# A change to a kernel

A Trainium2 kernel in raw Bass. Each change is traced through the code before it is run; then its result is given, and at the end why.

## The inputs

From the reference program:

~~~python
kernel_name = 'mk_adj_preln_d2_adj_r2_6bee4f'
~~~

The reference program's inputs, by name, type and shape:

~~~text
x: float32 [16, 512, 256]
adj: int32 [16, 512, 512]
L0_gnn_W1: float32 [256, 512]
L0_gnn_att_src1: float32 [4, 128]
L0_gnn_att_dst1: float32 [4, 128]
L0_gnn_b1: float32 [512]
L0_gnn_W2: float32 [512, 256]
L0_gnn_att_src2: float32 [1, 256]
L0_gnn_att_dst2: float32 [1, 256]
L0_gnn_b2: float32 [256]
L1_gnn_W: float32 [256, 256]
L1_gnn_a: float32 [512, 1]
~~~

## The kernel

This version passes the check below. Parts that the changes do not touch are left out, as marked.

~~~python
from contextlib import ExitStack
from typing import NamedTuple
import concourse.bass as bass
from concourse import mybir
P = 128
F32 = mybir.dt.float32
F32R = mybir.dt.float32r
BF16 = mybir.dt.bfloat16
I32 = mybir.dt.int32
ALU = mybir.AluOpType
ACT = mybir.ActivationFunctionType
AX = mybir.AxisListType
BATCHES = 16
NODES = 512
DIM = 256
HEADS = 4
HEAD_DIM = 128
WIDE = HEADS * HEAD_DIM
NC = NODES // P
KC = DIM // P
EPS = 1e-5
SETTLED = {"after": 1, "front": 10, "back": 12, "tail": 2}
SLOPE = 0.2
FALL = 1.0 - SLOPE
GRAPHS = {"after": -1, "front": 0, "back": 1, "tail": 2}
class Graph(NamedTuple):
    n: object
    half: object
    slot: int
# ... lines 30 to 32 left out
        self.looped = even is not None
# ... lines 34 to 40 left out
        self.after, self.front, self.back, self.tail = graph(-1), graph(0), graph(1), graph(2)
# ... lines 42 to 47 left out
class Ring:
    def __init__(self, *order):
        self.order = order
        self.of = {g: sum(c for _, graph, c in order if graph == g) for g in GRAPHS}
        assert sum(self.of.values()) % 2 == 0
    def before(self, s):
        n = count_before(s, self.of)
        return n, (self.of["after"] + self.of["back"]) % 2 if s.looped else n % 2
    def use(self, s, name, i=0):
        at = i
        for what, graph, count in self.order:
            if what == name:
                break
            if s.has(graph):
                at += count
        base, odd = self.before(s)
        return base + at, (odd + at) % 2
    def last(self, s, back):
        base, odd = self.before(s)
        return base - back, (odd + back) % 2
def older(use):
    return not isinstance(use, int) or use >= 2
TURN = Ring(("elu3", "back", 1), ("mask", "front", 2), ("elu0", "front", 1),
            ("hn2", "back", KC), ("elu1", "front", 1), ("hn1", "after", KC), ("elu2", "front", 1))
# ... lines 72 to 77 stand in the diff
def steps(engine, step):
    for t in range(-1, 2):
        step(Step(t))
    with engine.Fori(0, (BATCHES - 4) // 2) as i:
        for t in range(2):
            step(Step(t, i))
    for t in range(BATCHES - 2, BATCHES + 2):
        step(Step(t))
def gat_block(nc, x, adj, W1, src1, dst1, b1, W2, src2, dst2, b2, W3, a3, out):
    with ExitStack() as ctx:
        def sb(name, shape, dt=F32):
            return ctx.enter_context(nc.sbuf_tensor(name, shape, dt))
        def bank(name):
            return ctx.enter_context(nc.psum_tensor(name, [P, 512], F32))
        def sem(name):
            return ctx.enter_context(nc.semaphore(name))
        ident = sb("ident", [P, P])
# ... lines 95 to 110 stand in the diff
        count = [sb(f"count{s}", [P, NC]) for s in range(2)]
        keep = sb("keep", [P, NC])
        empty = sb("empty", [P, NC])
        class Norm:
            def __init__(self, name):
                self.halves = sb(f"halves_{name}", [P, NC, 6])
                self.stats = sb(f"stats_{name}", [P, NC, 2])
# ... lines 118 to 124 stand in the diff
                self.heads = heads
# ... lines 126 to 143 stand in the diff
        rz1 = sb("rz1", [P, 2 * HEADS, 2])
# ... lines 145 to 159 stand in the diff
        turn_b = [bank(f"turn{i}") for i in range(2)]
        proj_b = [bank(f"proj{i}") for i in range(2)]
        sums_b = [bank(f"sums{i}") for i in range(2)]
        rows_b = [bank(f"rows{i}") for i in range(2)]
# ... lines 164 to 175 stand in the diff
        mask_made = sem("mask_made")
        xb_made = sem("xb_made")
        var_made = [sem(f"var_made{i}") for i in range(2)]
# ... lines 179 to 184 stand in the diff
        prob_full = [sem(f"prob_full{i}") for i in range(3)]
        cols_made = [sem(f"cols_made{i}") for i in range(3)]
        diag_made = [sem(f"diag_made{i}") for i in range(3)]
        q_made = [sem(f"q_made{i}") for i in range(2)]
        split_made = [sem(f"split_made{i}") for i in range(3)]
        r_made = [sem(f"r_made{i}") for i in range(2)]
        y1_made = sem("y1_made")
        y2_made = sem("y2_made")
        y3_made = sem("y3_made")
        ez_made = sem("ez_made")
        elu_made = sem("elu_made")
        low_row_made = sem("low_row_made")
        expo_made = sem("expo_made")
        e3_made = sem("e3_made")
        rz3_made = sem("rz3_made")
        small_made = sem("small_made")
        out_made = sem("out_made")
        x_v = x.rearrange("b (c p) d -> b p c d", p=P)
        adj_v = adj.rearrange("b (c p) d -> b p c d", p=P)
        out_v = out.rearrange("b (c p) d -> b p c d", p=P)
        def spread(row):
            return row.to_broadcast([P, row.shape[1]])
        block = ctx.enter_context(nc.Block())
        @block.sync
# ... lines 209 to 248 stand in the diff
            nc.gpsimd.memset(half_power[:], -0.5)
            nc.gpsimd.memset(eps[:], EPS)
            nc.gpsimd.memset(ident[:], 0.0).then_inc(pool_settled, 1)
# ... lines 252 to 254 left out
                                    pattern=[[-1, P]], channel_multiplier=1).then_inc(pool_consts, 1)
            for lift in (0, 32):
                nc.gpsimd.affine_select(out=pick_f, in_=pick_f, compare_op=ALU.not_equal, fill=1.0, base=-lift,
# ... lines 258 to 263 stand in the diff
                                        ).then_inc(eps_added[which], 1)
# ... lines 265 to 271 stand in the diff
                        g, at = h // 2, h % 2 * HEAD_DIM
                        nc.gpsimd.tensor_tensor(
# ... lines 274 to 279 stand in the diff
                    if s.looped or s.tail.n > 0:
                        pool.wait_ge(out_stored, s.tail.n * 16)
                    nc.gpsimd.tensor_tensor(o[:], small[:], xb[s.tail.slot][:], ALU.add).then_inc(out_made, 1)
                if s.front:
                    if s.tail:
                        pool.wait_ge(out_made, s.tail.n + 1)
                    if not s.looped and s.t == 0:
                        pool.wait_ge(w_loaded, 16 * 8)
                    pool.wait_ge(x_loaded[s.front.slot], s.front.half * 16 + 16)
# ... lines 289 to 298 stand in the diff
            def from_proj(s, name, i, dst):
# ... lines 300 to 314 stand in the diff
                act.wait_ge(rows_free, use + 1)
                nc.scalar.activation(sc.r[:], sc.rel[:], ACT.Exp, scale=FALL)
                nc.scalar.activation(low, sc.rel[:], ACT.Exp, scale=SLOPE).then_inc(r_made[which], 1)
            def elu_exp(h, use):
# ... lines 319 to 328 stand in the diff
                nc.scalar.activation(small[:, 2 * a:2 * a + 2, :], sums_b[b][:].rearrange("p (c f) -> p c f", c=2),
                                     ACT.Copy, scale=SLOPE).then_inc(small_made, 1)
            def mask_turned(s, j):
                use, b = TURN.use(s, "mask", j)
                act.wait_ge(turn_full, use + 1)
                for k in range(2):
                    c = 2 * j + k
                    last = nc.scalar.activation(maskT[s.front.slot][:, c, :],
                                                turn_b[b][:].bitcast(BF16)[:, k * NODES:(k + 1) * NODES], ACT.Copy,
                                                accum_out=count[s.front.slot][:, c:c + 1])
# ... lines 339 to 348 stand in the diff
            def step(s):
                if s.front:
                    if s.looped or s.t != 0:
                        act.wait_ge(y1_made, s.front.n * HEADS)
                    proj1(s, 0)
                if s.tail:
                    use, b = ROWS.use(s, "q3")
                    act.wait_ge(rows_full, use + 1)
                    nc.scalar.activation(low_row[:], rows_b[b][:], ACT.Copy, scale=SLOPE).then_inc(low_row_made, 1)
# ... lines 358 to 385 left out
                if s.back:
                    from_proj(s, "proj2", 3, xl2[:, 3, :])
                if s.front:
                    mask_turned(s, 0)
                    mask_turned(s, 1)
                if s.back:
                    q_row(s, "2", 1, sc2)
# ... lines 393 to 403 stand in the diff
                    elu_exp(0, SUMS.use(s, "head0", 1)[0])
                    elu_turned(s, 0)
                    elu_exp(1, SUMS.use(s, "head1", 1)[0])
                if s.back:
                    relu_turned(s, "hn2", norm2)
                if s.front:
                    elu_turned(s, 1)
                if s.back:
                    for c in range(NC):
                        from_proj(s, "proj3", c, xl3[:, c, :])
                if s.front:
                    elu_exp(2, SUMS.use(s, "head2", 1)[0])
                if s.after:
                    relu_turned(s, "hn1", norm1)
                if s.front:
# ... lines 419 to 424 stand in the diff
            settled = [0]
            def settle(instruction):
                settled[0] = settled[0] + 1
                instruction.then_inc(dve_settled, 1)
                dve.wait_ge(dve_settled, settled[0])
            nc.vector.memset(minus_one[:], -1.0)
            nc.vector.memset(ones[:], 1.0)
            for sc in (sc1, sc2, sc3):
                nc.vector.memset(sc.cols[:], 0.0)
                nc.vector.memset(sc.diag[:], 0.0)
                nc.vector.memset(sc.split[:].bitcast(F32), 0.0)
            dve.wait_ge(pool_consts, 1)
            nc.vector.tensor_copy(ident_b[:], ident[:])
            prepared = [0]
            def weights_settle(instruction):
# ... lines 440 to 465 stand in the diff
                    last = nc.vector.bn_stats(norm.halves[:, c, :], src[:, c, :])
                settle(last)
            def moments(which, norm):
                for c in range(NC):
                    last = nc.vector.bn_aggr(norm.stats[:, c, :], norm.halves[:, c, :])
                last.then_inc(var_made[which], 1)
            def normalise(b, which, norm, src):
                dve.wait_ge(rstd_made[which], b.n + 1)
                for c in range(NC):
                    last = nc.vector.tensor_scalar(norm.out[:, c, :], src[:, c, :], norm.stats[:, c, 0:1],
                                                   norm.rstd[:, c:c + 1], ALU.subtract, ALU.mult)
                last.then_inc(hn_made[which], 1)
            def rows_of(s, b, name, which, sc):
                use, k = ROWS.use(s, "rows" + name)
                dve.wait_ge(rows_full, use + 1)
                h = sc.heads
# ... lines 482 to 504 stand in the diff
                dve.wait_ge(rows_full, use + 1)
                h = sc.heads
                nc.vector.tensor_tensor(sc.rel[:], sc.cols[:, :, 0:h],
                                        rows_b[k][:, None, 0:h].to_broadcast([P, NC, h]), ALU.add
                                        ).then_inc(rows_free, 1)
            def weights(s, b, name, i, which, sc, into, chunks=range(NC)):
                row, k = ROWS.use(s, name)
                if chunks[0] == 0:
                    dve.wait_ge(rows_full, row + 1)
# ... lines 514 to 518 left out
                if chunks[-1] == NC - 1:
                    nc.vector.engine_nop().then_inc(rows_free, 1)
            def head_weights(s, h, chunks=range(NC)):
                weights(s, s.front, f"q1_{h}", h, 0, sc1, prob1[h % 2], chunks)
            def head_out(h, uses):
                for a, (use, k) in enumerate(uses):
# ... lines 525 to 527 left out
                    for c in range(2):
                        last = nc.vector.scalar_tensor_tensor(
                            out=z1[h % 2][:, 2 * a + c, :], in0=S[:, c, 0:HEAD_DIM], scalar=rz1[:, 2 * h + a, c:c + 1],
                            in1=bias1[:, h * HEAD_DIM:(h + 1) * HEAD_DIM], op0=ALU.mult, op1=ALU.add)
                    last.then_inc(sums_free, 1)
            def elu_out(s, b, h):
                dve.wait_ge(ez_made, b.n * HEADS + (h + 1))
                if h == 2:
                    use, _ = TURN.use(s, "elu0")
                    dve.wait_ge(turn_full, use + 1)
                nc.vector.scalar_tensor_tensor(out=elu[h % 2][:], in0=ez[h % 2][:], scalar=1.0, in1=z1[h % 2][:],
                                               op0=ALU.min, op1=ALU.max).then_inc(elu_made, 1)
            def layer_out(s, c):
                use, k = SUMS.use(s, "sum2", c)
                dve.wait_ge(sums_full, use + 1)
                settle(nc.vector.reciprocal(rz2[:, c:c + 1], sums_b[k][:, DIM:DIM + 1]))
                if c == 0:
                    dve.wait_ge(xb_made, s.back.n + 1)
                x1 = xb[s.back.slot][:, c, :]
                nc.vector.scalar_tensor_tensor(out=x1, in0=sums_b[k][:, 0:DIM], scalar=rz2[:, c:c + 1],
                                               in1=x1, op0=ALU.mult, op1=ALU.add).then_inc(sums_free, 1)
            def weights3(s, c):
# ... lines 550 to 556 stand in the diff
            def leaky_sums(s, a):
                use, k = SUMS.use(s, "sum3", a)
# ... lines 559 to 562 left out
            def columns(s, name, n, src, sc):
                use, _ = PROJ.use(s, "proj" + name, n - 1)
                dve.wait_ge(proj_free, use + 1)
                if name == "1":
                    for g in range(2):
                        nc.vector.tensor_copy(sc.cols[:, :, 2 * g:2 * g + 2], src[:, :, g, 256:258])
                        last = nc.vector.tensor_copy(sc.cols[:, :, 32 + 2 * g:34 + 2 * g], src[:, :, g, 258:260])
                else:
                    nc.vector.tensor_copy(sc.cols[:, :, 0:1], src[:, :, DIM:DIM + 1])
                    last = nc.vector.tensor_copy(sc.cols[:, :, 32:33], src[:, :, DIM + 1:DIM + 2])
                last.then_inc(cols_made[int(name) - 1], 1)
            def step(s):
# ... lines 575 to 578 left out
                if s.tail:
                    use, k = ROWS.use(s, "shift3")
                    dve.wait_ge(rows_full, use + 1)
                    nc.vector.tensor_scalar(low_col[:], sc3.cols[:, :, 32], rows_b[k][:, 0:1], 0.0,
                                            ALU.subtract, ALU.max).then_inc(rows_free, 1)
                    dve.wait_ge(rows_free, use + 1)
                    nc.vector.tensor_scalar(keep[:], count[s.tail.slot][:], 1.0, None, ALU.min)
                    settle(nc.vector.tensor_scalar(low_col[:], low_col[:], -FALL, None, ALU.mult))
                    settle(nc.vector.tensor_scalar(empty[:], keep[:], -1.0, 1.0, ALU.mult, ALU.add))
                if s.back:
                    head_out(3, [SUMS.last(s, 2), SUMS.last(s, 1)])
                if s.tail:
# ... lines 591 to 597 stand in the diff
                if s.back:
                    elu_out(s, s.back, 3)
# ... lines 600 to 610 left out
                if s.front:
                    use, _ = TURN.use(s, "mask", 1)
                    dve.wait_ge(turn_full, use + 1)
                    for c in range(NC):
                        own = mask[s.front.slot][:, c, c * P:(c + 1) * P]
                        last = nc.vector.tensor_tensor(own, own, ident_b[:], ALU.max)
# ... lines 617 to 619 left out
                if s.after:
                    k = s.after.slot
                    dve.wait_ge(x_loaded[k], s.after.half * 16 + 16)
# ... lines 623 to 657 left out
                if s.back:
                    layer_out(s, 3)
                    use, _ = SUMS.use(s, "sum2", NC - 1)
# ... lines 661 to 668 left out
                if s.back:
                    normalise(s.back, 1, norm2, xb[s.back.slot])
# ... lines 671 to 673 left out
                if s.after:
                    normalise(s.after, 0, norm1, x_in[s.after.slot])
                if s.front:
# ... lines 677 to 684 stand in the diff
                    columns(s, "3", NC, xl3, sc3)
                    rows_of(s, s.back, "3", 2, sc3)
                    split(s.back, 2, sc3)
                assert s.looped or settled[0] - begun == sum(SETTLED[g] for g in SETTLED if s.has(g))
            steps(dve, step)
        @block.tensor
        def _(pe):
            def turn_bank(s, name, i=0):
                use, b = TURN.use(s, name, i)
                if older(use):
                    pe.wait_ge(turn_free, use - 1)
                return turn_b[b]
            def rows_bank(s, name):
# ... lines 698 to 700 left out
                return rows_b[b]
            def turn_nodes(s, b, name, which, norm):
                pe.wait_ge(hn_made[which], b.n + 1)
                for k in range(KC):
                    T = turn_bank(s, name, k)
# ... lines 706 to 718 stand in the diff
                R = rows_bank(s, "rows" + name)
                for c in range(NC):
                    last = nc.tensor.transpose(R[:, c * P:(c + 1) * P], sc.cols[:, c, :], ident[:])
                last.then_inc(rows_full, 1)
            def shift(s, b, name, which, sc):
                pe.wait_ge(diag_made[which], b.n + 1)
                R = rows_bank(s, "shift" + name)
                nc.tensor.matmul(R[:, 0:sc.heads], ones[:], sc.diag[:, 0:sc.heads], start=True, stop=True
                                 ).then_inc(rows_full, 1)
            def spread_row(s, b, name, i, which, sc):
                pe.wait_ge(split_made[which], b.n + 1)
                R = rows_bank(s, name)
                nc.tensor.matmul(R[:], pick[:, i, :], sc.split[:], start=True, stop=True).then_inc(rows_full, 1)
            def weigh(s, name, i, j, per_bank, which, weight, of, n, y, d):
                use, k = SUMS.use(s, name, i)
                if j == 0 and older(use):
                    pe.wait_ge(sums_free, use - 1)
                for c in range(NC):
                    if d == 0:
                        pe.wait_ge(prob_full[which], of + (c + 1))
                    last = nc.tensor.matmul(sums_b[k][:, j * n:(j + 1) * n], weight[:, c, d * P:(d + 1) * P], y(c),
                                            start=(c == 0), stop=(c == NC - 1))
                if j == per_bank - 1:
                    last.then_inc(sums_full, 1)
            def head(s, h, a):
                if a == 0:
                    pe.wait_ge(y1_made, s.front.n * HEADS + (h + 1))
# ... lines 746 to 748 left out
            def turn_elu(s, b, h):
                pe.wait_ge(elu_made, b.n * HEADS + (h + 1))
                T = turn_bank(s, f"elu{h}")
                for c in range(NC):
                    last = nc.tensor.transpose(T[:, c * P:(c + 1) * P], elu[h % 2][:, c, :], ident[:])
# ... lines 754 to 773 stand in the diff
                    proj1(s, 0)
# ... lines 775 to 785 stand in the diff
                        for k in range(2):
                            for c in range(NC):
                                at = k * NODES + c * P
                                last = nc.tensor.transpose(T[:, at:at + P],
                                                           mask[s.front.slot][:, c, (2 * j + k) * P:(2 * j + k + 1) * P],
                                                           ident_b[:])
# ... lines 792 to 801 stand in the diff
                    shift(s, s.front, "1", 0, sc1)
                if s.back:
                    proj2(s, 2)
# ... lines 805 to 808 left out
                if s.tail:
                    pe.wait_ge(y3_made, s.tail.n * NC + NC)
# ... lines 811 to 827 left out
                if s.back:
                    pe.wait_ge(y2_made, s.back.n * NC + NC)
# ... lines 830 to 841 left out
                    head(s, 2, 1)
                if s.back:
# ... lines 844 to 864 stand in the diff
        "L0_gnn_att_src2", "L0_gnn_att_dst2", "L0_gnn_b2", "L1_gnn_W", "L1_gnn_a"]
def kernel(**inputs):
# ... lines 867 to 880 left out
~~~

## The check

Each version is built for the chip and then run in the instruction-level simulator with its race detector on. The run must end, and the outputs must be finite and agree with the reference within bounds. A version can fail by a data race, a semaphore race, a deadlock, NaN or inf, wrong values, a read of memory that it has not written, or a refusal by the build. The simulator fills memory that was never written with NaN and refuses most reads of bytes that still belong to an earlier tile. The race detector takes semaphore waits and drains, with what follows from them, as order. Queue order serves between TensorE's matmuls and transposes, except in the row-tile case below; on another engine it does not order a compute instruction's write after an earlier compute instruction's read, whatever the distance. It also counts as data races, when nothing orders them, two engines on one PSUM bank and 32-partition quadrant, reads included; two matmuls from different row tiles of one tiling mode into one bank and quadrant; and two Pool instructions in which different Q7 cores both read or both write the same 16 partitions, the cores being counted from each operand's start partition. A wait on an engine's compute instruction covers its earlier compute instructions. Most reads of SBUF or PSUM bytes last written under another tensor's name are refused, padding included.

## Change 1, to the kernel above

~~~diff
--- before.py
+++ after.py
@@ -72,6 +72,8 @@
 PROJ = Ring(("proj1", "front", 2 * NC), ("proj2", "back", NC), ("proj3", "back", NC))
 SUMS = Ring(("sum3", "tail", 2), ("head0", "front", 2), ("sum2", "back", NC), ("head1", "front", 2),
             ("head2", "front", 2), ("head3", "front", 2))
+WHOLE = Ring(("elu3", "back", 1), ("elu0", "front", 1), ("hn2", "back", KC), ("elu1", "front", 1),
+             ("hn1", "after", KC), ("elu2", "front", 1))
 ROWS = Ring(("shift3", "tail", 1), ("q3", "tail", 1), ("rows1", "front", 1), ("shift1", "front", 1),
             ("q1_0", "front", 1), ("rows2", "back", 1), ("shift2", "back", 1), ("q2", "back", 1),
             ("q1_1", "front", 1), ("q1_2", "front", 1), ("q1_3", "front", 1), ("rows3", "back", 1))
@@ -95,16 +97,16 @@
         ident_b = sb("ident_b", [P, P], BF16)
         ones = sb("ones", [P, P])
         pick = sb("pick", [P, HEADS, P], F32R)
-        w1 = sb("w1", [P, KC, 2, 260])
-        w2 = sb("w2", [P, NC, DIM + 2])
-        w3 = sb("w3", [P, KC, DIM + 2])
+        w1 = [sb(f"w1_{i}", [P, KC, 2, 260], F32R) for i in range(2)]
+        w2 = [sb(f"w2_{i}", [P, HEADS, DIM + 2], F32R) for i in range(2)]
+        w3 = [sb(f"w3_{i}", [P, KC, DIM + 2], F32R) for i in range(2)]
         bias1 = sb("bias1", [P, WIDE])
         bias2 = sb("bias2", [P, DIM])
         minus_one = sb("minus_one", [P, 1])
         eps = sb("eps", [P, NC])
         half_power = sb("half_power", [P, NC])
         x_in = [sb(f"x_in{s}", [P, NC, DIM]) for s in range(2)]
-        adj_in = [sb(f"adj_in{s}", [P, NC, NODES], I32) for s in range(2)]
+        adj_in = sb("adj_in", [P, NC, NODES], I32)
         xb = [sb(f"xb{s}", [P, NC, DIM]) for s in range(2)]
         mask = [sb(f"mask{s}", [P, NC, NODES], BF16) for s in range(2)]
         maskT = [sb(f"maskT{s}", [P, NC, NODES], BF16) for s in range(2)]
@@ -118,7 +120,7 @@
                 self.var = sb(f"var_{name}", [P, NC])
                 self.rstd = sb(f"rstd_{name}", [P, NC])
                 self.out = sb(f"hn_{name}", [P, NC, DIM])
-                self.T = sb(f"hT_{name}", [P, KC, NODES])
+                self.T = [sb(f"hT_{name}_{i}", [P, KC, NODES], F32R) for i in range(2)]
         norm1, norm2 = Norm("1"), Norm("2")
         class Scores:
             def __init__(self, name, heads):
@@ -126,18 +128,17 @@
                 self.cols = sb(f"cols_{name}", [P, NC, P])
                 self.neg = sb(f"neg_{name}", [P, 1])
                 self.diag = sb(f"diag_{name}", [P, HEADS])
-                self.row = sb(f"row_{name}", [P, NODES])
-                self.q = sb(f"q_{name}", [P, NODES]) if name != "3" else None
+                self.at = {"1": 32, "2": 64, "3": 0}[name]
+                self.split_at = 0 if name == "3" else 32
                 self.split = sb(f"split_{name}", [P, NODES], F32R)
                 self.rel = sb(f"rel_{name}", [P, NC, heads])
                 self.r = sb(f"r_{name}", [P, NC, heads])
+        row = sb("row", [P, NODES])
         sc1, sc2, sc3 = Scores("1", HEADS), Scores("2", 1), Scores("3", 1)
         xl1 = sb("xl1", [P, NC, 2, 260])
         y1 = sb("y1", [P, NC, HEADS, HEAD_DIM + 1])
         xl2 = sb("xl2", [P, NC, DIM + 2])
-        y2 = sb("y2", [P, NC, DIM + 1])
         xl3 = sb("xl3", [P, NC, DIM + 2])
-        y3 = sb("y3", [P, NC, DIM])
         prob1 = [sb(f"prob1_{s}", [P, NC, NODES]) for s in range(2)]
         prob2 = sb("prob2", [P, NC, NODES])
         prob3 = sb("prob3", [P, NC, NODES])
@@ -145,15 +146,19 @@
         z1 = [sb(f"z1_{s}", [P, NC, HEAD_DIM]) for s in range(2)]
         ez = [sb(f"ez_{s}", [P, NC, HEAD_DIM]) for s in range(2)]
         elu = [sb(f"elu_{s}", [P, NC, HEAD_DIM]) for s in range(2)]
-        h2T = sb("h2T", [P, HEADS, NODES])
+        h2T = [sb(f"h2T_{i}", [P, HEADS, NODES], F32R) for i in range(2)]
+        whole = [sb(f"whole{i}", [P, NODES]) for i in range(2)]
         rz2 = sb("rz2", [P, NC])
         low_row = sb("low_row", [P, NODES])
         low_col = sb("low_col", [P, NC])
-        expo = sb("expo", [P, NC, NODES])
         z3 = sb("z3", [P, NC])
         rz3 = sb("rz3", [P, NC])
         small = sb("small", [P, NC, DIM])
         o = sb("o", [P, NC, DIM])
+        w1_whole = prob2[:].rearrange("p c n -> p (c n)")[:, 0:KC * 520].rearrange("p (k g f) -> p k g f", k=KC, g=2)
+        w2_whole = prob1[1][:].rearrange("p c n -> p (c n)")[:, 0:HEADS * (DIM + 2)].rearrange("p (k f) -> p k f", k=HEADS)
+        w3_whole = prob1[1][:].rearrange("p c n -> p (c n)")[:, HEADS * (DIM + 2):(HEADS + KC) * (DIM + 2)
+                                                            ].rearrange("p (k f) -> p k f", k=KC)
         att1 = o[:].rearrange("p c f -> p (c f)").rearrange("p (t n) -> p t n", t=2)
         att2, att3 = small[:, 0:2, :], small[:, 2:4, :]
         pick_f = low_row[:].rearrange("p (h m) -> p h m", h=HEADS)
@@ -164,12 +169,14 @@
         w1_loaded = sem("w1_loaded")
         w_loaded = sem("w_loaded")
         x_loaded = [sem(f"x_loaded{s}") for s in range(2)]
-        adj_loaded = [sem(f"adj_loaded{s}") for s in range(2)]
+        adj_loaded = sem("adj_loaded")
         out_stored = sem("out_stored")
         pool_consts = sem("pool_consts")
         w1_ready = sem("w1_ready")
         w_ready = sem("w_ready")
         w_settled = sem("w_settled")
+        hi_made = sem("hi_made")
+        features_split = sem("features_split")
         dve_settled = sem("dve_settled")
         pool_settled = sem("pool_settled")
         eps_added = [sem(f"eps_added{i}") for i in range(2)]
@@ -179,6 +186,7 @@
         rstd_made = [sem(f"rstd_made{i}") for i in range(2)]
         hn_made = [sem(f"hn_made{i}") for i in range(2)]
         turn_full, turn_free = sem("turn_full"), sem("turn_free")
+        lo_made = sem("lo_made")
         proj_full, proj_free = sem("proj_full"), sem("proj_free")
         sums_full, sums_free = sem("sums_full"), sem("sums_free")
         rows_full, rows_free = sem("rows_full"), sem("rows_free")
@@ -209,40 +217,33 @@
         def _(sp):
             sp.dma_start(x_in[0][:], x_v[0]).then_inc(x_loaded[0], 16)
             for g in range(2):
-                sp.dma_start(w1[:, :, g, 0:256], W1.rearrange("(c p) n -> p c n", p=P)[:, :, g * 256:g * 256 + 256]
+                sp.dma_start(w1_whole[:, :, g, 0:256], W1.rearrange("(c p) n -> p c n", p=P)[:, :, g * 256:g * 256 + 256]
                              ).then_inc(w1_loaded, 16)
             sp.dma_start(att1[:, 0, :], spread(src1.rearrange("(o h) f -> o (h f)", o=1))).then_inc(w1_loaded, 16)
             sp.dma_start(att1[:, 1, :], spread(dst1.rearrange("(o h) f -> o (h f)", o=1))).then_inc(w1_loaded, 16)
-            sp.dma_start(adj_in[0][:], adj_v[0]).then_inc(adj_loaded[0], 16)
-            sp.dma_start(w2[:, :, 0:DIM], W2.rearrange("(c p) n -> p c n", p=P)).then_inc(w_loaded, 16)
+            sp.dma_start(adj_in[:], adj_v[0]).then_inc(adj_loaded, 16)
+            sp.dma_start(w2_whole[:, :, 0:DIM], W2.rearrange("(c p) n -> p c n", p=P)).then_inc(w_loaded, 16)
             sp.dma_start(att2[:, 0, :], spread(src2)).then_inc(w_loaded, 16)
             sp.dma_start(att2[:, 1, :], spread(dst2)).then_inc(w_loaded, 16)
-            sp.dma_start(w3[:, :, 0:DIM], W3.rearrange("(c p) n -> p c n", p=P)).then_inc(w_loaded, 16)
+            sp.dma_start(w3_whole[:, :, 0:DIM], W3.rearrange("(c p) n -> p c n", p=P)).then_inc(w_loaded, 16)
             a3_v = a3.rearrange("(t f) o -> t (f o)", t=2)
             sp.dma_start(att3[:, 0, :], spread(a3_v[0:1, :])).then_inc(w_loaded, 16)
             sp.dma_start(att3[:, 1, :], spread(a3_v[1:2, :])).then_inc(w_loaded, 16)
             sp.dma_start(bias1[:], spread(b1.rearrange("(o n) -> o n", o=1))).then_inc(w_loaded, 16)
             sp.dma_start(bias2[:], spread(b2.rearrange("(o n) -> o n", o=1))).then_inc(w_loaded, 16)
             sp.dma_start(x_in[1][:], x_v[1]).then_inc(x_loaded[1], 16)
-            sp.dma_start(adj_in[1][:], adj_v[1]).then_inc(adj_loaded[1], 16)
-            def load(b):
-                sp.wait_ge(xb_made, b.n + 1)
-                sp.wait_ge(hn_made[0], b.n + 1)
-                sp.dma_start(x_in[b.slot][:], x_v[b.n + 2]).then_inc(x_loaded[b.slot], 16)
-                sp.wait_ge(mask_made, b.n + 1)
-                sp.dma_start(adj_in[b.slot][:], adj_v[b.n + 2]).then_inc(adj_loaded[b.slot], 16)
-            def store(n):
-                sp.wait_ge(out_made, n + 1)
-                sp.dma_start(out_v[n], o[:]).then_inc(out_stored, 16)
-            load(Graph(0, 0, 0))
-            with sp.Fori(0, (BATCHES - 4) // 2) as i:
-                load(Graph(i * 2 + 1, i, 1))
-                store(i * 2)
-                load(Graph(i * 2 + 2, i + 1, 0))
-                store(i * 2 + 1)
-            load(Graph(BATCHES - 3, 0, 1))
-            for n in range(BATCHES - 4, BATCHES):
-                store(n)
+            def step(s):
+                if s.front and s.after:
+                    sp.wait_ge(mask_made, s.front.n + 1)
+                    sp.dma_start(adj_in[:], adj_v[s.after.n]).then_inc(adj_loaded, 16)
+                if s.tail:
+                    sp.wait_ge(out_made, s.tail.n + 1)
+                    sp.dma_start(out_v[s.tail.n], o[:]).then_inc(out_stored, 16)
+                if s.front and (s.looped or s.t < BATCHES - 2):
+                    sp.wait_ge(xb_made, s.front.n + 1)
+                    sp.wait_ge(hn_made[0], s.front.n + 1)
+                    sp.dma_start(x_in[s.front.slot][:], x_v[s.front.n + 2]).then_inc(x_loaded[s.front.slot], 16)
+            steps(sp, step)
             sp.wait_ge(out_stored, 16 * BATCHES)
         @block.gpsimd
         def _(pool):
@@ -258,6 +259,13 @@
                                         pattern=[[-1, HEADS], [0, P]], channel_multiplier=1).then_inc(pool_settled, 1)
                 pool.wait_ge(pool_settled, 3 + lift // 32)
             nc.gpsimd.tensor_copy(pick[:], pick_f).then_inc(pool_consts, 1)
+            pool.wait_ge(hi_made, 1)
+            nc.gpsimd.tensor_tensor(w1[1][:, :, :, 0:256], w1_whole[:, :, :, 0:256],
+                                    w1[0][:, :, :, 0:256].bitcast(F32), ALU.subtract).then_inc(features_split, 1)
+            pool.wait_ge(hi_made, 2)
+            for w, w_whole in ((w2, w2_whole), (w3, w3_whole)):
+                nc.gpsimd.tensor_tensor(w[1][:, :, 0:DIM], w_whole[:, :, 0:DIM], w[0][:, :, 0:DIM].bitcast(F32),
+                                        ALU.subtract).then_inc(features_split, 1)
             def rstd(b, which, norm):
                 pool.wait_ge(var_made[which], b.n + 1)
                 nc.gpsimd.tensor_tensor(norm.var[:], norm.stats[:, :, 1], eps[:], ALU.add
@@ -265,7 +273,15 @@
                 pool.wait_ge(eps_added[which], b.n + 1)
                 nc.gpsimd.tensor_tensor(norm.rstd[:], norm.var[:], half_power[:], ALU.pow
                                         ).then_inc(rstd_made[which], 1)
+            def lesser(s, name, i, parts, at):
+                use, b = WHOLE.use(s, name, i)
+                turn, _ = TURN.use(s, name, i)
+                pool.wait_ge(turn_free, turn + 1)
+                nc.gpsimd.tensor_tensor(parts[1][:, at, :], whole[b][:], parts[0][:, at, :].bitcast(F32), ALU.subtract
+                                        ).then_inc(lo_made, 1)
             def step(s):
+                if s.back:
+                    lesser(s, "elu3", 0, h2T, 3)
                 if s.front:
                     pool.wait_ge(r_made[0], s.front.n + 1)
                     for h in range(HEADS):
@@ -274,6 +290,8 @@
                             y1[:, :, h, 0:HEAD_DIM], xl1[:, :, g, at:at + HEAD_DIM],
                             y1[:, :, h, HEAD_DIM:HEAD_DIM + 1].to_broadcast([P, NC, HEAD_DIM]), ALU.mult
                         ).then_inc(y1_made, 1)
+                if s.after:
+                    rstd(s.after, 0, norm1)
                 if s.tail:
                     use, _ = SUMS.use(s, "sum3", 1)
                     pool.wait_ge(sums_free, use + 1)
@@ -289,10 +307,19 @@
                     nc.gpsimd.tensor_tensor(xb[s.front.slot][:], x_in[s.front.slot][:],
                                             bias2[:, None, :].to_broadcast([P, NC, DIM]), ALU.add
                                             ).then_inc(xb_made, 1)
+                if s.front:
+                    lesser(s, "elu0", 0, h2T, 0)
+                if s.back:
+                    rstd(s.back, 1, norm2)
+                    for c in range(KC):
+                        lesser(s, "hn2", c, norm2.T, c)
+                if s.front:
+                    lesser(s, "elu1", 0, h2T, 1)
                 if s.after:
-                    rstd(s.after, 0, norm1)
-                if s.back:
-                    rstd(s.back, 1, norm2)
+                    for c in range(KC):
+                        lesser(s, "hn1", c, norm1.T, c)
+                if s.front:
+                    lesser(s, "elu2", 0, h2T, 2)
             steps(pool, step)
         @block.scalar
         def _(act):
@@ -300,15 +327,22 @@
                 use, b = PROJ.use(s, name, i)
                 act.wait_ge(proj_full, use + 1)
                 nc.scalar.copy(dst, proj_b[b][:, 0:dst.shape[-1]]).then_inc(proj_free, 1)
+            def split_turned(s, name, i, parts, at, function, bias):
+                use, b = TURN.use(s, name, i)
+                act.wait_ge(turn_full, use + 1)
+                nc.scalar.activation(parts[0][:, at, :], turn_b[b][:], function, bias=bias)
+                use, k = WHOLE.use(s, name, i)
+                if older(use):
+                    act.wait_ge(lo_made, use - 1)
+                nc.scalar.activation(whole[k][:], turn_b[b][:], function, bias=bias).then_inc(turn_free, 1)
             def relu_turned(s, name, norm):
                 for c in range(KC):
-                    use, b = TURN.use(s, name, c)
-                    act.wait_ge(turn_full, use + 1)
-                    nc.scalar.activation(norm.T[:, c, :], turn_b[b][:], ACT.Relu).then_inc(turn_free, 1)
+                    split_turned(s, name, c, norm.T, c, ACT.Relu, 0.0)
             def q_row(s, name, which, sc):
                 use, _ = ROWS.use(s, "rows" + name)
                 act.wait_ge(rows_free, use + 1)
-                nc.scalar.activation(sc.q[32:32 + sc.heads, :], sc.row[32:32 + sc.heads, :], ACT.Exp, scale=-FALL
+                q = row[sc.at:sc.at + sc.heads, :]
+                nc.scalar.activation(q, q, ACT.Exp, scale=-FALL
                                      ).then_inc(q_made[which], 1)
             def r_cols(s, name, which, sc, low):
                 use, _ = ROWS.use(s, "shift" + name)
@@ -319,10 +353,7 @@
                 act.wait_ge(sums_free, use + 1)
                 nc.scalar.activation(ez[h % 2][:], z1[h % 2][:], ACT.Exp, bias=minus_one[:]).then_inc(ez_made, 1)
             def elu_turned(s, h):
-                use, b = TURN.use(s, f"elu{h}")
-                act.wait_ge(turn_full, use + 1)
-                nc.scalar.activation(h2T[:, h, :], turn_b[b][:], ACT.Identity, bias=minus_one[:]
-                                     ).then_inc(turn_free, 1)
+                split_turned(s, f"elu{h}", 0, h2T, h, ACT.Identity, minus_one[:])
             def low_sums(s, a):
                 use, b = SUMS.use(s, "sum3", a)
                 act.wait_ge(sums_full, use + 1)
@@ -339,10 +370,10 @@
                 last.then_inc(turn_free, 1)
             def exps3(s, c):
                 act.wait_ge(expo_made, s.tail.n * NC + (c + 1))
-                nc.scalar.activation(expo[:, c, :], expo[:, c, :], ACT.Exp, scale=keep[:, c:c + 1]).then_inc(e3_made, 1)
+                nc.scalar.activation(prob3[:, c, :], prob3[:, c, :], ACT.Exp, scale=keep[:, c:c + 1]).then_inc(e3_made, 1)
             def scale3(s, c):
                 act.wait_ge(rz3_made, s.tail.n * NC + (c + 1))
-                nc.scalar.activation(y3[:, c, :], xl3[:, c, 0:DIM], ACT.Copy, scale=rz3[:, c:c + 1]).then_inc(y3_made, 1)
+                nc.scalar.activation(xl3[:, c, 0:DIM], xl3[:, c, 0:DIM], ACT.Copy, scale=rz3[:, c:c + 1]).then_inc(y3_made, 1)
             def proj1(s, c):
                 for g in range(2):
                     from_proj(s, "proj1", 2 * c + g, xl1[:, c, g, :])
@@ -393,11 +424,11 @@
                 if s.tail:
                     low_sums(s, 0)
                 if s.back:
-                    r_cols(s, "2", 1, sc2, y2[:, :, DIM:DIM + 1])
+                    r_cols(s, "2", 1, sc2, xl2[:, :, DIM:DIM + 1])
                     act.wait_ge(r_made[1], s.back.n + 1)
                     for c in range(NC):
-                        nc.scalar.activation(y2[:, c, 0:DIM], xl2[:, c, 0:DIM], ACT.Copy,
-                                             scale=y2[:, c, DIM:DIM + 1]).then_inc(y2_made, 1)
+                        nc.scalar.activation(xl2[:, c, 0:DIM], xl2[:, c, 0:DIM], ACT.Copy,
+                                             scale=xl2[:, c, DIM:DIM + 1]).then_inc(y2_made, 1)
                 if s.tail:
                     low_sums(s, 1)
                 if s.front:
@@ -419,6 +450,11 @@
                     elu_turned(s, 2)
             act.wait_ge(pool_consts, 1)
             nc.scalar.activation(rz2[:], eps[:], ACT.Exp)
+            act.wait_ge(w1_loaded, 16 * 4)
+            nc.scalar.copy(w1[0][:, :, :, 0:256], w1_whole[:, :, :, 0:256]).then_inc(hi_made, 1)
+            act.wait_ge(w_loaded, 16 * 8)
+            nc.scalar.copy(w2[0][:, :, 0:DIM], w2_whole[:, :, 0:DIM])
+            nc.scalar.copy(w3[0][:, :, 0:DIM], w3_whole[:, :, 0:DIM]).then_inc(hi_made, 1)
             steps(act, step)
         @block.vector
         def _(dve):
@@ -440,26 +476,30 @@
                 prepared[0] += 1
                 instruction.then_inc(w_settled, 1)
                 dve.wait_ge(w_settled, prepared[0])
+            def split_columns(parts, w_whole):
+                weights_settle(nc.vector.tensor_copy(parts[0], w_whole))
+                return nc.vector.tensor_tensor(parts[1], w_whole, parts[0].bitcast(F32), ALU.subtract)
             def prepare_w1():
                 dve.wait_ge(w1_loaded, 16 * 4)
                 for t in range(2):
                     for g in range(2):
-                        part = expo[:, 0:KC, 0:256]
+                        part = prob3[:, 0:KC, 0:256]
                         weights_settle(nc.vector.tensor_tensor(
-                            part, w1[:, :, g, 0:256],
+                            part, w1_whole[:, :, g, 0:256],
                             att1[:, t, None, g * 256:g * 256 + 256].to_broadcast([P, KC, 256]), ALU.mult))
-                        weights_settle(nc.vector.tensor_reduce(w1[:, :, g, 256 + 2 * t:258 + 2 * t],
+                        weights_settle(nc.vector.tensor_reduce(w1_whole[:, :, g, 256 + 2 * t:258 + 2 * t],
                                                                part.rearrange("p c (h f) -> p c h f", h=2),
                                                                AX.X, ALU.add))
-                nc.vector.engine_nop().then_inc(w1_ready, 1)
+                split_columns([w[:, :, :, 256:260] for w in w1], w1_whole[:, :, :, 256:260]).then_inc(w1_ready, 1)
             def prepare_w2_w3():
                 dve.wait_ge(w_loaded, 16 * 8)
-                for t in range(2):
-                    for w, att, n in ((w2, att2, NC), (w3, att3, KC)):
-                        part = expo[:, 0:n, 0:DIM]
-                        weights_settle(nc.vector.tensor_tensor(part, w[:, :, 0:DIM],
+                for w, w_whole, att, n in ((w2, w2_whole, att2, HEADS), (w3, w3_whole, att3, KC)):
+                    for t in range(2):
+                        part = prob3[:, 0:n, 0:DIM]
+                        weights_settle(nc.vector.tensor_tensor(part, w_whole[:, :, 0:DIM],
                                                                att[:, t, None, :].to_broadcast([P, n, DIM]), ALU.mult))
-                        weights_settle(nc.vector.tensor_reduce(w[:, :, DIM + t:DIM + t + 1], part, AX.X, ALU.add))
+                        weights_settle(nc.vector.tensor_reduce(w_whole[:, :, DIM + t:DIM + t + 1], part, AX.X, ALU.add))
+                    split_columns([half[:, :, DIM:DIM + 2] for half in w], w_whole[:, :, DIM:DIM + 2])
                 nc.vector.tensor_scalar(bias1[:], bias1[:], 1.0, None, ALU.add).then_inc(w_ready, 1)
             def half_moments(norm, src):
                 for c in range(NC):
@@ -482,23 +522,23 @@
                 settle(nc.vector.tensor_reduce(sc.neg[0:h, :], rows_b[k][0:h, :], AX.X, ALU.max, negate=True))
                 nc.vector.tensor_scalar(sc.diag[0:h, 0:h], ident[0:h, 0:h], sc.neg[0:h, :], None, ALU.mult
                                         ).then_inc(diag_made[which], 1)
+                mine = row[sc.at:sc.at + h, :]
                 if which < 2:
                     settle(nc.vector.tensor_copy(sc.neg[32:32 + h, :], sc.neg[0:h, :]))
-                    nc.vector.tensor_scalar(sc.row[32:32 + h, :], rows_b[k][32:32 + h, :], sc.neg[32:32 + h, :], 0.0,
+                    nc.vector.tensor_scalar(mine, rows_b[k][32:32 + h, :], sc.neg[32:32 + h, :], 0.0,
                                             ALU.subtract, ALU.max).then_inc(rows_free, 1)
                 else:
-                    nc.vector.tensor_scalar(sc.row[0:h, :], rows_b[k][0:h, :], sc.neg[0:h, :], None, ALU.add
+                    nc.vector.tensor_scalar(mine, rows_b[k][0:h, :], sc.neg[0:h, :], None, ALU.add
                                             ).then_inc(rows_free, 1)
                     dve.wait_ge(rows_free, use + 1)
             def split(b, which, sc):
                 h = sc.heads
                 if which < 2:
                     dve.wait_ge(q_made[which], b.n + 1)
-                    whole, hi, lo = sc.q, 32, 0
-                else:
-                    whole, hi, lo = sc.row, 0, 32
-                settle(nc.vector.tensor_copy(sc.split[hi:hi + h, :], whole[hi:hi + h, :]))
-                nc.vector.tensor_tensor(sc.split[lo:lo + h, :], whole[hi:hi + h, :], sc.split[hi:hi + h, :].bitcast(F32),
+                hi, lo = sc.split_at, 32 - sc.split_at
+                mine = row[sc.at:sc.at + h, :]
+                settle(nc.vector.tensor_copy(sc.split[hi:hi + h, :], mine))
+                nc.vector.tensor_tensor(sc.split[lo:lo + h, :], mine, sc.split[hi:hi + h, :].bitcast(F32),
                                         ALU.subtract).then_inc(split_made[which], 1)
             def shifted(s, name, sc):
                 use, k = ROWS.use(s, "shift" + name)
@@ -550,7 +590,7 @@
                 n = s.tail.n * NC + (c + 1)
                 dve.wait_ge(e3_made, n)
                 nc.vector.scalar_tensor_tensor(out=prob3[:, c, :], in0=maskT[s.tail.slot][:, c, :],
-                                               scalar=empty[:, c:c + 1], in1=expo[:, c, :], op0=ALU.max,
+                                               scalar=empty[:, c:c + 1], in1=prob3[:, c, :], op0=ALU.max,
                                                op1=ALU.mult, accum_out=z3[:, c:c + 1]).then_inc(prob_full[2], 1)
                 dve.wait_ge(prob_full[2], n)
                 nc.vector.reciprocal(rz3[:, c:c + 1], z3[:, c:c + 1]).then_inc(rz3_made, 1)
@@ -591,7 +631,7 @@
                     use, k = ROWS.use(s, "q3")
                     dve.wait_ge(low_row_made, s.tail.n + 1)
                     for c in range(NC):
-                        nc.vector.scalar_tensor_tensor(out=expo[:, c, :], in0=low_row[:], scalar=low_col[:, c:c + 1],
+                        nc.vector.scalar_tensor_tensor(out=prob3[:, c, :], in0=low_row[:], scalar=low_col[:, c:c + 1],
                                                        in1=rows_b[k][:], op0=ALU.add, op1=ALU.max
                                                        ).then_inc(expo_made, 1)
                     nc.vector.engine_nop().then_inc(rows_free, 1)
@@ -677,8 +717,8 @@
                     head_out(2, [SUMS.use(s, "head2", a) for a in range(2)])
                 if s.after:
                     k = s.after.slot
-                    dve.wait_ge(adj_loaded[k], s.after.half * 16 + 16)
-                    nc.vector.tensor_scalar(mask[k][:], adj_in[k][:], 0, None, ALU.is_gt).then_inc(mask_made, 1)
+                    dve.wait_ge(adj_loaded, s.after.n * 16 + 16)
+                    nc.vector.tensor_scalar(mask[k][:], adj_in[:], 0, None, ALU.is_gt).then_inc(mask_made, 1)
                 if s.front:
                     elu_out(s, s.front, 2)
                 if s.back:
@@ -706,13 +746,17 @@
                     for c in range(NC):
                         last = nc.tensor.transpose(T[:, c * P:(c + 1) * P], norm.out[:, c, k * P:(k + 1) * P], ident[:])
                     last.then_inc(turn_full, 1)
-            def project(s, name, i, lhs, w):
+            def project(s, name, i, parts, c, w, wait=None):
                 use, b = PROJ.use(s, name, i)
                 if older(use):
                     pe.wait_ge(proj_free, use - 1)
-                n = w[0].shape[-1]
-                for k in range(len(lhs)):
-                    last = nc.tensor.matmul(proj_b[b][:, 0:n], lhs[k], w[k], start=(k == 0), stop=(k == len(lhs) - 1))
+                n, depth = w[0][0].shape[-1], len(w[0])
+                for k in range(depth):
+                    if k == depth - 1 and wait:
+                        wait()
+                    for a, v in ((0, 0), (0, 1), (1, 0)):
+                        last = nc.tensor.matmul(proj_b[b][:, 0:n], parts[a][:, k, c * P:(c + 1) * P], w[v][k],
+                                                start=(k == 0 and a == 0 and v == 0), stop=(k == depth - 1 and a == 1))
                 last.then_inc(proj_full, 1)
             def rows(s, b, name, which, sc):
                 pe.wait_ge(cols_made[which], b.n + 1)
@@ -754,20 +798,23 @@
                 last.then_inc(turn_full, 1)
             def proj1(s, c):
                 for g in range(2):
-                    project(s, "proj1", 2 * c + g, [norm1.T[:, k, c * P:(c + 1) * P] for k in range(KC)],
-                            [w1[:, k, g, :] for k in range(KC)])
+                    project(s, "proj1", 2 * c + g, norm1.T, c, [[w[:, k, g, :] for k in range(KC)] for w in w1])
             def proj2(s, c):
-                project(s, "proj2", c, [h2T[:, k, c * P:(c + 1) * P] for k in range(HEADS)],
-                        [w2[:, k, :] for k in range(HEADS)])
+                def elu3_ready():
+                    use, _ = WHOLE.use(s, "elu3")
+                    pe.wait_ge(lo_made, use + 1)
+                project(s, "proj2", c, h2T, c, [[w[:, k, :] for k in range(HEADS)] for w in w2],
+                        elu3_ready if c == 0 else None)
             def sum2(s, d):
-                weigh(s, "sum2", d, 0, 1, 1, prob2, s.back.n * NC, DIM + 1, lambda c: y2[:, c, :], d)
+                weigh(s, "sum2", d, 0, 1, 1, prob2, s.back.n * NC, DIM + 1, lambda c: xl2[:, c, 0:DIM + 1], d)
             def sum3(s, d):
-                weigh(s, "sum3", d // 2, d % 2, 2, 2, prob3, s.tail.n * NC, DIM, lambda c: y3[:, c, :], d)
+                weigh(s, "sum3", d // 2, d % 2, 2, 2, prob3, s.tail.n * NC, DIM, lambda c: xl3[:, c, 0:DIM], d)
             def step(s):
                 if s.front:
-                    pe.wait_ge(turn_free, TURN.before(s)[0] - (1 if s.looped or s.t > 0 else 0))
+                    pe.wait_ge(lo_made, WHOLE.before(s)[0] - (1 if s.looped or s.t > 0 else 0))
                     if not s.looped and s.t == 0:
                         pe.wait_ge(w1_ready, 1)
+                        pe.wait_ge(features_split, 1)
                 if s.tail:
                     shift(s, s.tail, "3", 2, sc3)
                 if s.front:
@@ -775,11 +822,12 @@
                 if s.tail:
                     spread_row(s, s.tail, "q3", 0, 2, sc3)
                 if s.front:
-                    for c in range(1, NC):
-                        proj1(s, c)
+                    proj1(s, 1)
+                    proj1(s, 2)
                 if s.back:
                     turn_elu(s, s.back, 3)
                 if s.front:
+                    proj1(s, 3)
                     pe.wait_ge(mask_made, s.front.n + 1)
                     for j in range(2):
                         T = turn_bank(s, "mask", j)[:].bitcast(BF16)
@@ -792,10 +840,10 @@
                         last.then_inc(turn_full, 1)
                     rows(s, s.front, "1", 0, sc1)
                 if s.back:
-                    use, _ = TURN.use(s, "elu3")
-                    pe.wait_ge(turn_free, use + 1)
                     if not s.looped and s.t == 1:
                         pe.wait_ge(w_ready, 1)
+                        pe.wait_ge(features_split, 3)
+                    pe.wait_ge(lo_made, WHOLE.before(s)[0])
                     proj2(s, 0)
                     proj2(s, 1)
                 if s.front:
@@ -844,21 +892,20 @@
                     turn_nodes(s, s.back, "hn2", 1, norm2)
                 if s.front:
                     turn_elu(s, s.front, 1)
-                if s.back:
-                    use, _ = TURN.use(s, "hn2", KC - 1)
-                    pe.wait_ge(turn_free, use + 1)
-                    for c in range(NC):
-                        project(s, "proj3", c, [norm2.T[:, k, c * P:(c + 1) * P] for k in range(KC)],
-                                [w3[:, k, :] for k in range(KC)])
                 if s.after:
                     turn_nodes(s, s.after, "hn1", 0, norm1)
                 if s.front:
                     head(s, 3, 0)
                 if s.back:
-                    rows(s, s.back, "3", 2, sc3)
+                    use, _ = WHOLE.use(s, "hn2", KC - 1)
+                    pe.wait_ge(lo_made, use + 1)
+                    for c in range(NC):
+                        project(s, "proj3", c, norm2.T, c, [[w[:, k, :] for k in range(KC)] for w in w3])
                 if s.front:
                     turn_elu(s, s.front, 2)
                     head(s, 3, 1)
+                if s.back:
+                    rows(s, s.back, "3", 2, sc3)
             pe.wait_ge(pool_consts, 2)
             steps(pe, step)
 _INS = ["x", "adj", "L0_gnn_W1", "L0_gnn_att_src1", "L0_gnn_att_dst1", "L0_gnn_b1", "L0_gnn_W2",
~~~

### Trace

1. The diff, hunk by hunk:
   - `WHOLE` is a new ring over two SBUF tensors `whole0/1`.
   - `w1`, `w2`, `w3` become F32R pairs. `adj_in` becomes one tensor.
   - `Norm.T` becomes an F32R pair.
   - `Scores` loses `row` and `q`, gaining `at` (32, 64, 0) and `split_at` (32, 32, 0). One shared `row` [P, 512] appears. `y2`, `y3`, `expo` go.
   - `h2T` becomes a pair. `w1_whole` views `prob2`; `w2_whole` and `w3_whole` view `prob1[1]`.
   - Semaphores: one `adj_loaded`; new `hi_made`, `features_split`, `lo_made`.
   - SP loads go through `steps`.
   - Pool: subtractions for the weights, and `lesser`; `rstd` moves.
   - ACT: `split_turned`, `q_row` in place on `row`, in-place `prob3`, `xl3`, `xl2`, and weight copies.
   - DVE: `split_columns`, `rows_of`, `split`, `weights3`, mask from the single `adj_in`.
   - PE: `project` with three products per k; new waits; proj3 and rows3 move later.

2. Space, per partition.
   - Growth: w1 +4160, w2 +4128, w3 +2064, `T` +8192, h2T +8192, whole +4096, which is 30832.
   - Removed: adj −8192, rows and q −10240+2048, y2 −4112, y3 −4096, expo −8192, which is 32784.
   - The total shrinks by 1952 bytes, so it raises no question.

3. Does `WHOLE` keep parity in the loop? The counts are back 3, front 3, after 2, a sum of 8.
   - Before t=1, steps −1 and 0 contribute 2+(2+3)=7, which is odd. The loop's formula gives (2+3)%2=1. They agree.
   - Pool's `lesser` order is elu3, elu0, hn2, elu1, hn1, elu2, matching the ring.
   - ACT overwrites `whole[k]` only after `act.wait_ge(lo_made, use - 1)`, so the earlier read by Pool is ordered.

4. Are the operands of projections complete when PE reads them?
   - At t=0 the wait is `lo_made >= 2`, both hn1 parts. At t=1 it is 7−1=6, covering hn1 (elu2 is the seventh).
   - proj2 waits `WHOLE.before(s)[0]`, 7 at t=1, so elu0 to elu2 are in. `elu3_ready` then waits use+1=8 before k=3.
   - proj3 waits for the last hn2 part.
   - Each Pool subtraction waits `turn_free`, incremented by the ACT write of `whole`, so the greater part written before it is covered too.

5. Single `adj_in`: can two loads overlap, or can a load overwrite a mask read?
   - At t=0 SP waits `mask_made >= 1` and loads batch 1; at t=1 it waits 2. DVE waits `s.after.n * 16 + 16`, so 16 for batch 0 and 32 for batch 1.
   - One load is in flight at a time, and each follows the DVE read. At t=14 batch 15 is loaded; at t=15 `s.after` is absent.
   - x loads stop at t=13, reaching index 15. The store waits for out in the same step, and no wait on the printed lines points to a later step.

6. Aliased weight scratch: could DVE write `prob1[1]` or `prob2` while Pool or ACT still reads the weights there?
   - Pool finishes three subtractions before `steps`. Its first `rstd_made` follows them, and DVE's `normalise` at t=−1 waits `rstd_made[0] >= 1`, while probabilities come at t=0 or later.
   - Pool's `hi_made >= 2` puts ACT's reads before that as well.
   - DVE writes columns 256:260 of `w1_whole` while ACT reads 0:256, disjoint bytes. Each low column is written by `split_columns`, the rest by Pool.
   - PE waits `w1_ready` and `features_split` 1, then `w_ready` and 3, which closes first reads.

7. In-place features. `columns` copies `xl2[:, :, DIM:DIM + 2]` before the rows and shift chain that `r_cols` waits on, so the overwritten column DIM is no longer needed. `xl3` scaling touches 0:DIM only, while scores sit beyond.

8. The shared `row`: do the three layers collide in bytes? Layer 1 has partitions 32:36, layer 2 has 64:65, layer 3 has 0:1. They are disjoint. In `rows_of`, the layer-2 `tensor_scalar` takes PSUM partition 32 and a pointer scalar `sc.neg[32:33]`, its only SBUF input, and writes partition 64. `q_row` runs in place on partition 64 and has one tensor input. These raise nothing.

9. `split` is new in its pairing. The lines are `hi, lo = sc.split_at, 32 - sc.split_at`, `mine = row[sc.at:sc.at + h, :]`, and
   `nc.vector.tensor_tensor(sc.split[lo:lo + h, :], mine, sc.split[hi:hi + h, :].bitcast(F32), ...`.
   - Layer 1: `mine` starts at 32, `split` at 32. Equal.
   - Layer 3: 0 and 0. Equal.
   - Layer 2: at=64, split_at=32, so in0 is `row[64:65]` and in1 is `split_2[32:33]`. The start partitions are 64 and 32.
   - Before, both inputs were at 32, since `whole` was `sc.q` with the same `hi`.

10. Is that pairing legal? The Trainium skill, on two Vector instructions with no wait between them, says the compiler back end compares the start partitions of a `tensor_tensor`'s SBUF inputs and refuses the instruction with NCC_IBIR297 when they differ. Both operands are SBUF tensors, so no PSUM exception applies, and a bitcast does not move the start. The preceding `tensor_copy` from 64 to 32 has one input and is not caught. The instruction is unconditional for layer 2, although the exact line that calls `split` for "2" is left out; layer 2's query row needs `split_made[1]` for `spread_row`.

11. Weighing. Ring counts, adjacency reuse and aliased weights close on printed waits. The one fault is the layer-2 `tensor_tensor` with inputs at partitions 64 and 32. It does not depend on a schedule and is met at build time, ahead of any run. The forecast is a refusal by the build; the remaining doubt is whether this build applies that check.

Verdict before the run: the build refuses it (chance of passing: 13 in 100).

### Result

The version passed the check.

## Why change 1 passed

A near version failed with a data race:

~~~text
RaceCondition: Single-core race (core 0)
READ(h2T_1) without proper synchronization with prior op WRITE(h2T_1) which is Pool instruction #32, but this READ is only synchronized with Pool instructions through #31.
Prior Instruction I-198 :  PL TensorTensor wait:S[turn_free]>=9 out=[dt.float32r@h2T_1_set+1024:[[2048, 128], [1, 512]]] in=[dt.float32@whole0_set:[[512, 128], [1, 512]], dt.float32@h2T_0_set+1024:[[2048, 128], [1, 512]]] op=AluOpType.subtract  update:S[lo_made]++1
[cut]
~~~

From that version to this one:

~~~diff
--- before.py
+++ after.py
@@ -844,4 +844,5 @@
                         pe.wait_ge(w_ready, 1)
                         pe.wait_ge(features_split, 3)
+                    pe.wait_ge(lo_made, WHOLE.before(s)[0])
                     proj2(s, 0)
                     proj2(s, 1)
~~~

The riskiest place is PE's read of the lesser halves, which Pool now writes. Before the change, ACT wrote `h2T`, and `pe.wait_ge(turn_free, use + 1)` for elu3 covered every part. That wait is removed, and `turn_free` says nothing about Pool's later subtraction.

At t=1 the step opens with `lo_made` at least 7−1=6. The elu2 write is the seventh. `elu3_ready` asks for 8, but only before k=3, so k=2 comes earlier. The line `pe.wait_ge(lo_made, WHOLE.before(s)[0])` asks for 7 before `proj2(s, 0)` and closes this.

The near version lacks only that line. Its message names a Pool write to `h2T_1` at +1024, which is index 2 of 512-wide rows. It waits `S[turn_free]>=9` and reads `whole0`. elu2 at t=0 has turn use 8 and `WHOLE` use 6, even, so it fits. The reading matmul is cut from the message; likely it is proj2's k=2 product with `parts[1]`.

The deciding rule, from the check: a read on another engine needs a semaphore wait that covers the write.

The trace in hindsight. Step 10 went wrong. It took layer 2's `mine`, at partition 64, against `sc.split[hi:hi + h, :].bitcast(F32)`, at 32, as a certain refusal. The start partitions are right, and the Trainium skill does say that the compiler back end refuses such a `tensor_tensor` with NCC_IBIR297. This build accepted it, which shows only that the build in the check did not make that refusal. Step 11 noted the doubt whether this build applies that test, yet gave 13.

The same page section models when such an instruction, once running, can hang, a sign that it can be built; the trace did not apply that model. By it, the instruction leaves the last SBUF input quadrant at 2, so the next Vector instruction that reads SBUF is held if one of its SBUF inputs starts in another quadrant. Which instruction that is stands in lines left out. On a chip this is not run, and the pass settles neither refusal nor hang there.

Step 4 closed the real risk with the right counts.

To carry over. When a second engine takes over part of an operand, recount its semaphore for each slice at the first matmul that reads it, not only for the last slice. Keep apart a refusal that a skill page ascribes to the compiler back end and one that the check in use is known to make.
